# A change to a kernel

A Trainium2 kernel in raw Bass. Each change is traced through the code before it is run; then its result is given, and at the end why.

## The inputs

The reference program's inputs, by name, type and shape:

~~~text
L0_attn_x: float32 [16, 1024, 256]
L0_attn_ln_gamma: float32 [256]
L0_attn_ln_beta: float32 [256]
L0_attn_Wq: float32 [256, 256]
L0_attn_bq: float32 [256]
L0_attn_Wk: float32 [256, 256]
L0_attn_bk: float32 [256]
L0_attn_Wv: float32 [256, 256]
L0_attn_bv: float32 [256]
L0_attn_Wo: float32 [256, 256]
L0_attn_bo: float32 [256]
L0_ffn_combine_weights: float32 [2048, 8]
L0_ffn_top_idx: int32 [512, 8]
L0_ffn_W1: float32 [8, 256, 1024]
L0_ffn_b1: float32 [8, 1024]
L0_ffn_W2: float32 [8, 1024, 256]
L0_ffn_b2: float32 [8, 256]
L0_c: float32 [16, 256]
L0_wmod: float32 [256, 1536]
~~~

## The kernel

This version passes the check below. Parts that the changes do not touch are left out, as marked.

~~~python
from contextlib import ExitStack
import concourse.bass as bass
import numpy as np
from concourse import mybir
F32 = mybir.dt.float32
BF16 = mybir.dt.bfloat16
I32 = mybir.dt.int32
U32 = mybir.dt.uint32
ALU = mybir.AluOpType
ACT = mybir.ActivationFunctionType
AX = mybir.AxisListType
P = 128
HEADS = 16
NG = 4
HG = HEADS // NG
DMA = 16
# ... lines 17 to 21 left out
MASKED = -1.0e30
def wait_apart(eng, sem, value):
    eng.wait_ge(sem, value)
    eng.nop(nofuse=True)
def reuse(eng, sem, value):
    if not isinstance(value, int) or value > 0:
        eng.wait_ge(sem, value)
def split3(eng, link, src, hi, rest, mid, lo):
    link(eng.tensor_copy(hi, src))
    link(eng.tensor_tensor(rest, src, hi, ALU.subtract))
    link(eng.tensor_copy(mid, rest))
    return eng.tensor_tensor(lo, rest, mid, ALU.subtract)
def build(nc, a, out):
    x = a["L0_attn_x"]
    B, L, D = x.shape
    DH = D // HEADS
    T = L // P
    KC = D // P
    ROWS = len(Q_TERMS) * DH
    _, E, = a["L0_ffn_combine_weights"].shape
# ... lines 42 to 51 left out
    q_d = nc.dram_tensor("q_parts", [B, NG, 3, DH * HG, L], BF16, kind="Internal").ap()
    k_d = nc.dram_tensor("k_parts", [B, NG, 3, DH * HG, L], BF16, kind="Internal").ap()
    v_d = nc.dram_tensor("v_ones", [B, NG, P, T * HG * 2 * DH], F32, kind="Internal").ap()
    max_d = nc.dram_tensor("neg_max", [NG, 3, HG * T, P], BF16, kind="Internal").ap()
# ... lines 56 to 58 left out
    with ExitStack() as outer:
        keep = lambda n, s, d: outer.enter_context(nc.sbuf_tensor(n, s, d))
        ident = keep("ident", [P, P], F32)
        mask = keep("mask", [P, 512], F32)
# ... lines 63 to 67 left out
        ps = outer.enter_context(nc.psum_tensor("ps", [P, 8, 512], F32))
        phase0(nc, a, ps, ident, mask, rope, w_all, wo, bias3, ones3, mods_d, bias_d, out_bias_d, b2_d, tok_d)
        phase1(nc, x, ps, ident, rope, w_all, bias3, ones3, mods_d, resid_d, q_d, k_d, v_d)
        phase2(nc, B, L, ps, ident, mask, q_d, k_d, v_d, max_d, att_d)
        phase3(nc, B, L, D, ps, ident, wo, ones3, mods_d, out_bias_d, resid_d, att_d, sum_d, out)
        phase4(nc, a, SB, ps, ident, mask, ones3, mods_d, b2_d, tok_d, sum_d, out)
def phase0(nc, a, ps, ident, mask, rope, w_all, wo, bias3, ones3, mods_d, bias_d, out_bias_d, b2_d, tok_d):
    B, _, D = mods_d.shape
    KC = D // P
    E = tok_d.shape[1] - D
    T = rope.shape[1]
    scale = (D // HEADS) ** -0.5
    with ExitStack() as ctx:
        sb = lambda n, s, d: ctx.enter_context(nc.sbuf_tensor(n, s, d))
        sem = lambda n: ctx.enter_context(nc.semaphore(n))
# ... lines 83 to 118 left out
        loads = [
# ... lines 120 to 130 left out
            (ident[:, :], a["const_ident"]),
            (mask[:, :], a["const_mask"]),
# ... lines 133 to 140 left out
        def _(sp):
            for dst, src in loads:
                sp.dma_start(dst, src).then_inc(loaded, DMA)
            with nc.allow_non_contiguous_dma("one column per contraction chunk"):
                for dst, src in small:
                    sp.dma_start(dst, src).then_inc(loaded, DMA)
# ... lines 147 to 163 left out
        def _(pe):
            pe.wait_ge(loaded, LOADED)
            pe.wait_ge(silu_done, 1)
            for k in range(KC):
                last = pe.transpose(ps[:, 0, k * B:(k + 1) * B], silu[:, k * P:(k + 1) * P], ident[0:B, 0:B])
# ... lines 169 to 181 left out
        def _(dve):
# ... lines 183 to 203 left out
            link(dve.tensor_scalar(sign[:, :, :], gates, 0.0, 2.0, ALU.is_ge, ALU.mult))
# ... lines 205 to 224 left out
def phase1(nc, x, ps, ident, rope, w_all, bias3, ones3, mods_d, resid_d, q_d, k_d, v_d):
    B, L, D = x.shape
    T = L // P
    KC = D // P
    QK = 2 * D
    NV = HG * 2 * (D // HEADS)
    STORES = 2 * 3 * NG
    PS_X, PS_QK, PS_V, PS_T = 0, 2, 4, 6
    with ExitStack() as ctx:
        sb = lambda n, s, d: ctx.enter_context(nc.sbuf_tensor(n, s, d))
        sem = lambda n: ctx.enter_context(nc.semaphore(n))
# ... lines 236 to 263 left out
        ones_set = sem("p1_ones_set")
# ... lines 265 to 286 left out
        def run(eng, front, both, tail):
            front(batch(0, 0))
            both(batch(0, 1), batch(0, 0), first=True)
            both(batch(0, 2), batch(0, 1))
            with eng.Fori(1, B // 2 - 1) as it:
                both(batch(it, 1), batch(it, 0))
                both(batch(it, 2), batch(it, 1))
            last = B // 2 - 1
            both(batch(last, 1), batch(last, 0), more=False)
            both(None, batch(last, 1), more=False)
            tail(batch(last, 1))
        @block.sync
        def _(sp):
            def load(bt):
                b, half, p = bt
                reuse(sp, r_done, b * T - T)
                reuse(sp, h_done, b * T - T)
# ... lines 304 to 310 left out
            def store(bt):
# ... lines 312 to 317 left out
                for which, dst in enumerate((q_d, k_d)):
                    for g in range(NG):
                        for part in range(3):
                            sp.dma_start(dst[b, g, part],
                                         stage[64 * (g % 2):64 * (g % 2) + 64, p, part, 2 * which + g // 2, :]) \
                              .then_inc(stage_stored[p], DMA)
            def step(it, n, loads=True):
                store_residual(batch(it, n + 1))
                if loads:
                    load(batch(it, n + 3))
                store(batch(it, n))
# ... lines 329 to 332 left out
            step(0, 0)
            step(0, 1)
            with sp.Fori(1, B // 2 - 2) as it:
                step(it, 0)
                step(it, 1)
            step(B // 2 - 2, 0)
            step(B // 2 - 2, 1, loads=False)
            step(B // 2 - 1, 0, loads=False)
# ... lines 341 to 346 left out
        def _(dve):
# ... lines 348 to 379 left out
            def front_xn(bt):
# ... lines 381 to 384 left out
                reuse(dve, xt_done, b * T - T)
# ... lines 386 to 388 left out
            def rotate(bt, t):
# ... lines 390 to 392 left out
                reuse(dve, rope_done, b * T + t - 1)
                view = lambda y: y.rearrange("p (x i e) -> p x i e", i=8, e=2)
                cs = rope[:, t, :].rearrange("p (s i e) -> p s i e", s=2, e=2)
                tab = lambda s_: cs[:, s_:s_ + 1].to_broadcast([P, 32, 8, 2])
# ... lines 397 to 400 left out
                reuse(dve, qt_done, b * T + t - 1)
                src = lambda y: y[:, s, :].rearrange("p (a h i e) -> p a h i e", a=8, h=HG, e=2)
                dst = qr[:, s, :].rearrange("p (a i e h) -> p a h i e", a=8, h=HG, e=2)
                for e in range(2):
                    ins = dve.tensor_tensor(dst[:, :, :, :, e], src(m1)[:, :, :, :, e], src(m2)[:, :, :, :, 1 - e],
                                            ALU.add)
                ins.then_inc(rope_done, 1)
            def take_rest(bt, t):
# ... lines 409 to 411 left out
                reuse(dve, lo_done, b * T + t - 1)
# ... lines 413 to 415 left out
            def both(fr, bk, first=False, more=True):
                if fr is not None:
                    invert_x(fr)
                for t in range(T):
                    rotate(bk, t)
                    if fr is not None and 1 <= t <= 4:
                        take_h(fr, [2 * t - 2, 2 * t - 1])
                    if fr is not None and t == 5:
# ... lines 424 to 430 left out
                    elif not first:
                        take_rest(before(bk), T - 1)
                    if fr is not None and t == 6:
# ... lines 434 to 447 left out
            run(dve, front, both, lambda bk: take_rest(bk, T - 1))
        @block.scalar
        def _(act):
            def root(bt, which, ag, ready, done):
                b, half, p = bt
                reuse(act, rsh_done if which else rsx_done, b)
                act.wait_ge(ready, b + 1)
                nc.scalar.activation(sd[:, which, :], ag[:, p, :, 1], ACT.Sqrt, bias=eps[:, :]).then_inc(done, 1)
            def front(bt, tiles):
                b, half, p = bt
                if 0 in tiles:
                    act.wait_ge(statx, b + 1)
                    reuse(act, r_mul, b * T - T)
# ... lines 461 to 463 left out
            def copy_x(bt, t):
                b, half, p = bt
                act.wait_ge(xt_done, b * T + t + 1)
                reuse(act, v_done, b * T + t - 1)
                nc.scalar.copy(x_t[:, t % 2], ps[:, PS_X + t % 2, 0:D].rearrange("p (k n) -> p k n", k=KC)) \
                  .then_inc(xt_copied, 1)
            def copy_v(bt, t):
                b, half, p = bt
                act.wait_ge(v_done, b * T + t + 1)
                if t == 0:
                    reuse(act, v_stored[p], half * (DMA * NG))
                dst = v_st[:, p, :, t, :].rearrange("p g (h n) -> p g h n", h=HG)[:, :, :, 0:D // HEADS]
                nc.scalar.copy(dst, ps[:, PS_V + t % 2, 0:D].rearrange("p (g h n) -> p g h n", g=NG, h=HG)) \
                  .then_inc(v_copied, 1)
            def high(bt, t):
                b, half, p = bt
                act.wait_ge(qt_done, b * T + t + 1)
                if t == 0:
                    reuse(act, stage_stored[p], half * (DMA * STORES))
                nc.scalar.copy(stage[:, p, 0, :, t * P:(t + 1) * P],
                               ps[:, PS_T + t % 2, :].rearrange("p (a n) -> p a n", a=4)).then_inc(hi_done, 1)
            def middle(bt, t):
                b, half, p = bt
                act.wait_ge(rest_done, b * T + t + 1)
                nc.scalar.copy(stage[:, p, 1, :, t * P:(t + 1) * P],
                               rest[:, t % 2, :].rearrange("p (a n) -> p a n", a=4)).then_inc(mid_done, 1)
            def both(fr, bk, first=False, more=True):
                if first:
                    copy_x(bk, 0)
                for t in range(T):
# ... lines 494 to 496 left out
                    if fr is not None and t < 4:
# ... lines 498 to 500 left out
                    elif not first:
# ... lines 502 to 504 left out
                    elif not first:
                        middle(before(bk), T + t - 2)
                    if fr is not None and t == 5:
                        root(fr, 1, agh, agh_done, sdh_done)
                if fr is not None:
# ... lines 510 to 512 left out
            def alone(fr):
                act.wait_ge(ones_set, 1)
# ... lines 515 to 522 left out
            run(act, alone, both, tail)
        @block.gpsimd
        def _(pool):
            def scaled(bt, t):
                b, half, p = bt
                if t == 0:
                    pool.wait_ge(mod_in[p], half * DMA + DMA)
                    reuse(pool, xn_done, b * T - T)
# ... lines 531 to 534 left out
            def residual(bt, t):
                b, half, p = bt
                if t == 0:
                    reuse(pool, r_stored[p], half * DMA)
# ... lines 539 to 548 left out
                for t in range(T):
                    scaled(fr, t)
                for t in range(T):
                    residual(fr, t)
            def both(fr, bk, first=False, more=True):
                for t in range(T):
                    if t >= 2:
                        low(bk, t - 2)
                    elif not first:
                        low(before(bk), T + t - 2)
                    if fr is not None:
                        for u in (2 * (t % 4), 2 * (t % 4) + 1):
                            (scaled if t < 4 else residual)(fr, u)
            def tail(bk):
                low(bk, T - 2)
                low(bk, T - 1)
            pool.memset(v_st[:, :, :, :, :], 1.0).then_inc(ones_set, 1)
            run(pool, front, both, tail)
        @block.tensor
        def _(pe):
            def turn_x(bt, t):
                b, half, p = bt
                pe.wait_ge(xn_done, b * T + t + 1)
                reuse(pe, xt_copied, b * T + t - 1)
                for k in range(KC):
                    ins = pe.transpose(ps[:, PS_X + t % 2, k * P:(k + 1) * P], xn[:, p, t, k * P:(k + 1) * P], ident[:, :])
                ins.then_inc(xt_done, 1)
            def project(bt, t):
                b, half, p = bt
                pe.wait_ge(xt_copied, b * T + t + 1)
                reuse(pe, rope_mul, b * T + t - 1)
                for bank, lo, hi, done in ((PS_QK + t % 2, 0, QK, qk_done), (PS_V + t % 2, QK, 3 * D, v_done)):
                    if bank >= PS_V:
                        reuse(pe, v_copied, b * T + t - 1)
                    o = ps[:, bank, 0:hi - lo]
                    pe.matmul(o, ones3[:, :], bias3[:, lo:hi], start=True, stop=False)
                    for k in range(KC):
                        ins = pe.matmul(o, x_t[:, t % 2, k, :], w_all[:, k, lo:hi], start=False, stop=(k == KC - 1))
                    ins.then_inc(done, 1)
            def turn_qk(bt, t):
                b, half, p = bt
                pe.wait_ge(rope_done, b * T + t + 1)
                reuse(pe, rest_done, b * T + t - 1)
                for j in range(4):
                    ins = pe.transpose(ps[:, PS_T + t % 2, j * P:(j + 1) * P], qr[:, t % 2, j * P:(j + 1) * P], ident[:, :])
                ins.then_inc(qt_done, 1)
            def both(fr, bk, first=False, more=True):
                if first:
                    turn_x(bk, 0)
                for t in range(T):
                    if t + 1 < T:
                        turn_x(bk, t + 1)
                    project(bk, t)
                    if t >= 1:
                        turn_qk(bk, t - 1)
                    elif not first:
                        turn_qk(before(bk), T - 1)
                if fr is not None:
                    turn_x(fr, 0)
            run(pe, lambda fr: None, both, lambda bk: turn_qk(bk, T - 1))
def phase2(nc, B, L, ps, ident, mask, q_d, k_d, v_d, max_d, att_d):
    T = L // P
    DH = q_d.shape[3] // HG
    ROWS = len(Q_TERMS) * DH
    AUG = ROWS + 3
    HALF = L // 2
    PIECES = []
    for c in range(2):
        block = lambda j, at: (j, at, max(j * P, c * HALF), (c + 1) * HALF - max(j * P, c * HALF))
        PIECES += [(c, [block(j, 0)]) for j in range(4 * c + 1)]
        PIECES += [(c, [block(4 * c + 1, 0), block(4 * c + 3, 384)]), (c, [block(4 * c + 2, 0)])]
    diag = lambda piece: piece[1][0][0] >= 4 * piece[0]
    width = lambda piece: sum(w for _, _, _, w in piece[1])
    NPC = len(PIECES)
    NEXP = NPC * HG
    cut = lambda pieces: sum(len(p[1]) for p in pieces if diag(p))
    NSEL = cut(PIECES)
    LAG = 2
    FIRST_HALF = 3
    RING = 5
# ... lines 629 to 647 stand in the diff
    assert NS % 2 == 0 and len(FILLS) <= NEXP
    NLD = 9
    PS_A, PS_B, PS_O = 0, 4, 7
    BANKS = 3
    UNITS = NG
    AHEAD = 2
    with ExitStack() as ctx:
        sb = lambda n, s, d: ctx.enter_context(nc.sbuf_tensor(n, s, d))
        sem = lambda n: ctx.enter_context(nc.semaphore(n))
        many = lambda n, k: [sem(f"{n}{i}") for i in range(k)]
        q = sb("q_rows", [P, UNITS, HG, L], BF16)
# ... lines 659 to 673 stand in the diff
        m_hi, m_left, m_mid = sem("p2_m_hi"), sem("p2_m_left"), sem("p2_m_mid")
        m_parts, m_saved = sem("p2_m_parts"), sem("p2_m_saved")
        b_ready, exp_done, sel_done = sem("p2_b_ready"), sem("p2_exp"), sem("p2_sel")
        pv_done, o_copied = sem("p2_pv"), sem("p2_o_copied")
        o_stored = many("p2_o_stored", 2)
        block = ctx.enter_context(nc.Block())
        LAST = B - 1
        def unit(b, n):
            return b + n // NG, n % NG, b * NG + n
        def prior(un):
            b, g, u = un
# ... lines 685 to 690 stand in the diff
        def steps(eng, prologue, step, epilogue=lambda: None):
            prologue()
            for n in range(NG):
                step(unit(0, n), unit(0, n + AHEAD))
            with eng.Fori(1, LAST) as b:
                for n in range(NG):
                    step(unit(b, n), unit(b, n + AHEAD))
            for n in range(NG):
                step(unit(LAST, n), unit(LAST, n + AHEAD) if n + AHEAD < NG else None)
            epilogue()
        @block.sync
        def _(sp):
            def load(un):
                b, g, u = un
                row = lambda d, part, n: d[b, g, part:part + n].rearrange("s (d h) t -> (s d) h t", h=HG)
                for dst, src in (
                    (q[0:48, g], row(q_d, 0, 3)), (q[48:80, g], row(q_d, 0, 2)), (q[80:96, g], row(q_d, 0, 1)),
                    (k[0:16, g], row(k_d, 0, 1)), (k[16:32, g], row(k_d, 0, 1)), (k[32:48, g], row(k_d, 0, 1)),
                    (k[48:64, g], row(k_d, 1, 1)), (k[64:80, g], row(k_d, 1, 1)), (k[80:96, g], row(k_d, 2, 1)),
                ):
                    sp.dma_start(dst, src).then_inc(qk_in[g], DMA)
                sp.dma_start(v[:, g].rearrange("p t h n -> p (t h n)"), v_d[b, g]).then_inc(v_in[g], DMA)
            def maxima(un):
                b, g, u = un
                sp.wait_ge(m_parts, u + 1)
                sp.dma_start(max_d[g].rearrange("s r n -> r s n"), m3[:, g % 2]).then_inc(m_saved, DMA)
                sp.wait_ge(m_saved, u * DMA + DMA)
                sp.dma_start(q[ROWS:AUG, g].rearrange("s h t -> s (h t)"), max_d[g].rearrange("s r n -> s (r n)")) \
                  .then_inc(m_in[g], DMA)
            def store(un, c):
                b, g, u = un
                wait_apart(sp, o_copied, u * 2 + c + 1)
                sp.dma_start(att_d[b, g, :, c * HALF:(c + 1) * HALF], o_sb[:, c, :]).then_inc(o_stored[c], DMA)
            def prologue():
                for n in range(UNITS):
                    load(unit(0, n))
                maxima(unit(0, 0))
            def step(un, ahead):
                b, g, u = un
                final = isinstance(b, int) and b == LAST
                if not (isinstance(b, int) and b == 0 and g == 0):
                    was = prior(un)
                    if not (final and g):
                        wait_apart(sp, pv_done, was[2] * NPC + NPC)
                        load(unit(was[0], was[1] + NG))
                    store(was, 1)
                if not (final and g == NG - 1):
                    maxima(unit(b, g + 1))
                store(un, 0)
            def epilogue():
                store(unit(LAST, NG - 1), 1)
                for c in range(2):
                    sp.wait_ge(o_stored[c], B * NG * DMA)
            steps(sp, prologue, step, epilogue)
        @block.gpsimd
        def _(pool):
            def select(un, i):
                b, g, u = un
                wait_apart(pool, exp_done, u * NEXP + (i + 1) * HG)
                for _, at, _, _ in PIECES[i][1]:
                    own = prob[:, (g * NPC + i) % RING, :, at:at + P]
                    pool.affine_select(out=own, in_=own, compare_op=ALU.is_ge, fill=0.0, base=0,
                                       pattern=[[0, HG], [1, P]], channel_multiplier=-1).then_inc(sel_done, 1)
            def parts(un):
                b, g, u = un
                rest = m_rest[:, g % 2, :]
                wait_apart(pool, m_left, u + 1)
# ... lines 758 to 767 stand in the diff
                    parts(unit(LAST, NG - 1))
# ... lines 769 to 783 stand in the diff
                dve.wait_ge(turned, u + 1)
                reuse(dve, m_saved, u * DMA - DMA)
                dve.tensor_scalar(hi, src, -1.0, None, ALU.mult).then_inc(m_hi, 1)
                dve.wait_ge(m_hi, u + 1)
                dve.scalar_tensor_tensor(m_rest[:, g % 2, :], src, -1.0, hi, ALU.mult, ALU.subtract).then_inc(m_left, 1)
# ... lines 789 to 800 stand in the diff
                else:
# ... lines 802 to 835 stand in the diff
                for h in range(HG):
                    n = i * HG + h
                    act.wait_ge(b_ready, u * NEXP + n + 1)
                    if h == 0:
# ... lines 840 to 858 stand in the diff
                b, g, u = un
                s, half = FILLS[n]
                at = PS_A + 2 * (s % 2) + half
                if n == 0:
# ... lines 863 to 885 stand in the diff
                b, g, u = un
                pe.wait_ge(max_done, u + 1)
                pe.transpose(ps[0:HG * T, PS_A + 2 * (TURN % 2), 0:P], mx[:, g % 2].rearrange("p h t -> p (h t)"),
                             ident[:, :]).then_inc(turned, 1)
            def scores_for_exp(un, i, h):
                b, g, u = un
                n = i * HG + h
                if n == 0:
                    pe.wait_ge(m_in[g], b * DMA + DMA)
                reuse(pe, exp_done, earlier(u, g, n, NEXP))
                for j, at, q0, w in PIECES[i][1]:
                    ins = pe.matmul(ps[:, PS_B + bank(g, n), at:at + w], k[0:AUG, g, h, j * P:(j + 1) * P],
                                    q[0:AUG, g, h, q0:q0 + w], start=True, stop=True)
                ins.then_inc(b_ready, 1)
            def weigh(un, i):
                b, g, u = un
                c, blocks = PIECES[i]
                if i == 0:
                    pe.wait_ge(v_in[g], b * DMA + DMA)
                    reuse(pe, o_copied, u * 2)
                if i == FIRST_HALF:
                    pe.wait_ge(o_copied, u * 2 + 1)
                pe.wait_ge(exp_done, u * NEXP + (i + 1) * HG)
                if diag(PIECES[i]):
                    pe.wait_ge(sel_done, u * NSEL + cut(PIECES[:i + 1]))
                for j, at, q0, w in blocks:
                    for h in range(HG):
                        col = q0 - c * HALF
                        ins = pe.matmul(ps[32 * h:32 * h + 32, PS_O, col:col + w], v[:, g, j, h, :],
                                        prob[:, (g * NPC + i) % RING, h, at:at + w],
# ... lines 916 to 922 stand in the diff
                pe.wait_ge(ones_set, NG)
            def step(un, ahead, first=False):
                for i in range(NPC):
                    for h in range(HG):
                        scores_for_exp(un, i, h)
                        n = i * HG + h
                        if ahead is not None and n < len(FILLS):
                            fill(ahead, n)
                        if ahead is None and un[1] == NG - AHEAD and n == 4:
                            pe.wait_ge(a_free, B * NG * NR)
                            turn_max(unit(LAST, NG - 1))
                    if i >= LAG:
                        weigh(un, i - LAG)
                    elif not first:
                        weigh(prior(un), NPC + i - LAG)
            prologue()
            for n in range(NG):
                step(unit(0, n), unit(0, n + AHEAD), first=(n == 0))
            with pe.Fori(1, LAST) as b:
                for n in range(NG):
                    step(unit(b, n), unit(b, n + AHEAD))
            for n in range(NG):
                step(unit(LAST, n), unit(LAST, n + AHEAD) if n + AHEAD < NG else None)
            for i in range(NPC - LAG, NPC):
                weigh(unit(LAST, NG - 1), i)
def phase3(nc, B, L, D, ps, ident, wo, ones3, mods_d, out_bias_d, resid_d, att_d, sum_d, out):
    T = L // P
    KC = D // P
    DH = D // HEADS
    SB = (sum_d.shape[0] - P) // L
    PS_A, PS_T, PS_C = 0, 2, 4
    with ExitStack() as ctx:
        sb = lambda n, s, d: ctx.enter_context(nc.sbuf_tensor(n, s, d))
        sem = lambda n: ctx.enter_context(nc.semaphore(n))
        pair = lambda n: (sem(n + "0"), sem(n + "1"))
        att = sb("att_b", [P, 2, NG, L], F32)
        res = sb("res_b", [P, 2, T, D], F32)
        gate = sb("gate_b", [P, 2, D], F32)
        ob = sb("ob_b", [3, 2, D], BF16)
        wg = sb("wg", [P, 2, KC, D], F32)
        rec = sb("rec", [P, 2, HEADS], F32)
        norm = sb("norm", [P, 2, D], F32)
        n_t = sb("n_t", [P, 2, KC, P], F32)
        x2 = sb("x2", [P, 2, T, D], F32)
        att_in, small_in, res_in = pair("p3_att_in"), pair("p3_small_in"), pair("p3_res_in")
        wg_done = sem("p3_wg")
        at_done, rec_done, norm_done = sem("p3_at"), sem("p3_rec"), sem("p3_norm")
        nt_done, nt_copied = sem("p3_nt"), sem("p3_nt_copied")
        c_done, x2_done = sem("p3_c"), sem("p3_x2")
        stored = pair("p3_stored")
        block = ctx.enter_context(nc.Block())
        def loop(eng, work):
            for p in range(2):
                work(p, 0, p)
            with eng.Fori(1, B // 2) as it:
                for p in range(2):
                    work(it * 2 + p, it, p)
        def load(sp, b, p):
            sp.dma_start(att[:, p], att_d[b].rearrange("g p t -> p g t")).then_inc(att_in[p], DMA)
            sp.dma_start(res[:, p], resid_d[b]).then_inc(res_in[p], DMA)
            sp.dma_start(gate[:, p], mods_d[b, M_GA, :].partition_broadcast(P)).then_inc(small_in[p], DMA)
            sp.dma_start(ob[:, p], out_bias_d[b]).then_inc(small_in[p], DMA)
        @block.sync
        def _(sp):
            def store(b, p, dst):
                sp.wait_ge(x2_done, b * T + T)
                sp.dma_start(dst.rearrange("(t p) d -> p t d", p=P), x2[:, p]).then_inc(stored[p], DMA)
            load(sp, 0, 0)
            load(sp, 1, 1)
            for p in range(2):
                store(p, p, sum_d[p * L:(p + 1) * L] if p < SB else out[p])
                load(sp, p + 2, p)
            with sp.Fori(1, B // 2 - 1) as it:
                for p in range(2):
                    store(it * 2 + p, p, out[it * 2 + p])
                    load(sp, it * 2 + p + 2, p)
            for p in range(2):
                store(B - 2 + p, p, out[B - 2 + p])
            for p in range(2):
                sp.wait_ge(stored[p], DMA * (B // 2))
        @block.vector
        def _(dve):
            def work(b, half, p):
                dve.wait_ge(small_in[p], half * (2 * DMA) + 2 * DMA)
                reuse(dve, stored[p], half * DMA)
# ... lines 1008 to 1011 left out
                for t in range(T + 2):
                    if t < T:
                        s = t % 2
                        dve.wait_ge(at_done, b * T + t + 1)
                        heads = ps[:, PS_A + s, :].rearrange("p (h n) -> p h n", h=HEADS)
# ... lines 1017 to 1019 left out
                        reuse(dve, nt_done, b * T + t - 1)
                        dve.tensor_tensor(norm[:, s, :].rearrange("p (h n) -> p h n", h=HEADS), heads[:, :, 0:DH],
                                          rec[:, s, :].rearrange("p (h o) -> p h o", o=1).to_broadcast([P, HEADS, DH]),
# ... lines 1023 to 1030 left out
        def _(act):
            def work(b, half, p):
                for t in range(T):
                    act.wait_ge(nt_done, b * T + t + 1)
                    reuse(act, c_done, b * T + t - 1)
                    nc.scalar.copy(n_t[:, t % 2], ps[:, PS_T + t % 2, 0:D].rearrange("p (k n) -> p k n", k=KC)) \
# ... lines 1037 to 1039 left out
        def _(pe):
            def work(b, half, p):
                pe.wait_ge(att_in[p], half * DMA + DMA)
                for t in range(T + 2):
                    s = t % 2
                    if t < T:
                        reuse(pe, norm_done, b * T + t - 1)
                        for g in range(NG):
                            ins = pe.transpose(ps[:, PS_A + s, g * P:(g + 1) * P], att[:, p, g, t * P:(t + 1) * P],
                                               ident[:, :])
                        ins.then_inc(at_done, 1)
                    if 1 <= t <= T:
                        r = t - 1
                        pe.wait_ge(norm_done, b * T + r + 1)
                        reuse(pe, nt_copied, b * T + r - 1)
                        for k in range(KC):
                            ins = pe.transpose(ps[:, PS_T + r % 2, k * P:(k + 1) * P],
                                               norm[:, r % 2, k * P:(k + 1) * P], ident[:, :])
                        ins.then_inc(nt_done, 1)
                    if t >= 2:
# ... lines 1060 to 1063 left out
                        reuse(pe, x2_done, b * T + r - 1)
# ... lines 1065 to 1070 left out
def phase4(nc, a, SB, ps, ident, mask, ones3, mods_d, b2_d, tok_d, sum_d, out):
    SEL, W = tok_d.shape
    D = mods_d.shape[2]
    E = W - D
    C = a["L0_ffn_top_idx"].shape[0]
    FF = a["L0_ffn_W1"].shape[2]
    KC, CT, FT, NT = D // P, C // P, FF // P, SEL // P
# ... lines 1078 to 1081 left out
    with ExitStack() as ctx:
        sb = lambda n, s, d: ctx.enter_context(nc.sbuf_tensor(n, s, d))
        sem = lambda n: ctx.enter_context(nc.semaphore(n))
# ... lines 1085 to 1105 left out
        first = sb("first", [P, E * CT], F32)
        later = sb("later", [P, P], F32)
        same = sb("same", [P, 2, CT, P], F32)
# ... lines 1109 to 1137 left out
        def _(sp):
# ... lines 1139 to 1142 left out
            with nc.allow_non_contiguous_dma("a few indices per row"):
# ... lines 1144 to 1165 left out
        def _(pool):
# ... lines 1167 to 1185 left out
            for i, n in enumerate(range(BY_DVE, NT)):
# ... lines 1187 to 1201 left out
        def _(dve):
# ... lines 1203 to 1226 left out
            dve.tensor_scalar(later[:, :], mask[:, 384:512], 0.0, None, ALU.is_lt).then_inc(chain, 1)
# ... lines 1228 to 1230 left out
            dve.tensor_scalar(second[:, :], idxf[:, :], float(SEL // SB), None, ALU.is_ge).then_inc(chain, 1)
            dve.tensor_scalar(first[:, :], idxf[:, :], float(SEL // SB), None, ALU.is_lt).then_inc(chain, 1)
# ... lines 1233 to 1235 left out
            def repeats(e):
                own = slice(e * CT, (e + 1) * CT)
# ... lines 1238 to 1240 left out
                dve.tensor_tensor(same[:, e % 2], ps[:, PS_I, :].rearrange("p (c n) -> p c n", c=CT),
                                  idxf[:, own].rearrange("p (c o) -> p c o", o=1).to_broadcast([P, CT, P]),
                                  ALU.is_equal).then_inc(same_done, 1)
                dve.wait_ge(same_done, e + 1)
                dve.tensor_tensor(twice[:, :, :], same[:, e % 2],
                                  later[:, :].rearrange("p (o n) -> p o n", o=1).to_broadcast([P, CT, P]),
                                  ALU.mult).then_inc(twice_done, 1)
                dve.wait_ge(twice_done, e + 1)
                dve.tensor_reduce(again[:, own], twice[:, :, :], AX.X, ALU.max).then_inc(dest_chain, 1)
# ... lines 1250 to 1252 left out
                dve.tensor_tensor(again[:, own], again[:, own], away[:, own], ALU.mult).then_inc(dest_chain, 1)
                dve.wait_ge(dest_chain, 3 * e + 2)
                dve.tensor_tensor(again[:, own], again[:, own], idxf[:, own], ALU.add).then_inc(dest_chain, 1)
                dve.wait_ge(dest_chain, 3 * e + 3)
                dve.tensor_copy(dest[:, own], again[:, own]).then_inc(dest_done, 1)
            def gate_rows(n):
# ... lines 1259 to 1263 left out
                dve.scalar_tensor_tensor(gate[:, n % 2, :], mods[:, 0, 2, :], first[:, n:n + 1], gate1[:, n % 2, :],
# ... lines 1265 to 1285 left out
        def _(act):
# ... lines 1287 to 1289 left out
            def take(n):
# ... lines 1291 to 1293 left out
                nc.scalar.copy(ys[:, n % YR, :], ps[:, PS_S, 0:D]).then_inc(s_copied, 1)
# ... lines 1295 to 1308 left out
        def _(pe):
            pe.wait_ge(loaded, DMA * NLOAD)
            pe.transpose(ps[:, PS_S, 0:E * FT], b1r[:, :], ident[0:E * FT, 0:E * FT]).then_inc(b1_done, 1)
            def turn(e):
                pe.wait_ge(g_in[e % 2], DMA * CT * (e // 2 + 1))
                for c in range(CT):
# ... lines 1315 to 1317 left out
                    for k in range(KC):
                        ins = pe.transpose(ps[:, PS_X + c % 2, k * P:(k + 1) * P], gx[:, e % 2, c, k * P:(k + 1) * P],
                                           ident[:, :])
                    ins.then_inc(gt_done, 1)
            def spread(e):
# ... lines 1323 to 1326 left out
                for c in range(CT):
                    n = e * CT + c
                    ins = pe.transpose(ps[:, PS_I, c * P:(c + 1) * P], idxf[:, n:n + 1].to_broadcast([P, P]), ident[:, :])
# ... lines 1330 to 1371 left out
def constants(L, DH, SEL):
# ... lines 1373 to 1378 left out
    return {
        "const_ident": np.eye(P, dtype=f),
        "const_mask": np.where(rel > 0, f(MASKED), f(0)).astype(f),
# ... lines 1382 to 1384 left out
def kernel(**inputs):
# ... lines 1386 to 1393 left out
    B, L, D = arrays['L0_attn_x'].shape
# ... lines 1395 to 1401 left out
~~~

## The check

Each version is built for the chip and then run in the instruction-level simulator with its race detector on. The run must end, and the outputs must be finite and agree with the reference within bounds. A version can fail by a data race, a semaphore race, a deadlock, NaN or inf, wrong values, a read of memory that it has not written, or a refusal by the build. The simulator fills memory that was never written with NaN and refuses most reads of bytes that still belong to an earlier tile.

## Change 1, to the kernel above

~~~diff
--- before.py
+++ after.py
@@ -629,19 +629,22 @@
     both_banks = lambda i, k0, w: [[[(h, i, 0, k0, w)], [(h + 1, i, 0, k0, w)]] for h in range(0, HG, 2)]
     four = lambda i, k0: [(h, i, h * P, k0, P) for h in range(HG)]
     pairs = lambda i, k0: [[(h, i, (h % 2) * 256, k0, 256) for h in (n, n + 1)] for n in range(0, HG, 2)]
-    SLOTS = [[four(0, 0), four(4, HALF)], pairs(1, 0)]
-    for i in (2, 3):
-        SLOTS += both_banks(i, 0, (i + 1) * P)
+    own = lambda i: four(i, i * P)
+    D_AT = (5, 11, 15, 19)
+    ND = len(D_AT)
+    TURN = 4
+    SLOTS = [[four(1, 0), four(5, HALF)], pairs(2, 0)] + both_banks(3, 0, 3 * P)
     for i in range(4, T):
         SLOTS += both_banks(i, 0, HALF)
-    SLOTS += [pairs(5, HALF)]
-    for i in (6, 7):
-        SLOTS += both_banks(i, HALF, (i - 3) * P)
-    TURN = 4
+    SLOTS += [pairs(6, HALF)] + both_banks(7, HALF, 3 * P)
     SLOTS.insert(TURN, None)
+    for n, s in enumerate(D_AT):
+        SLOTS.insert(s, [own(2 * n), own(2 * n + 1)])
     NS = len(SLOTS)
-    NR = NS - 1
-    real = lambda s: s - (s > TURN)
+    NA = NS - 1
+    NR = NA - ND
+    ready = lambda s: s + 1 - (s > TURN)
+    taken = lambda s: ready(s) - sum(d < s for d in D_AT)
     FILLS = []
     for s, slot in enumerate(SLOTS):
         FILLS += [(s, 0), (s, 1)]
@@ -659,15 +662,17 @@
         k = sb("k_rows", [P, UNITS, HG, L], BF16)
         v = sb("v_rows", [P, UNITS, T, HG, 2 * DH], F32)
         prob = sb("prob", [P, RING, HG, 512], F32)
-        unit_b = sb("unit_b", [P, P], BF16)
-        mask_b = sb("mask_b", [P, P], BF16)
+        dg = sb("dg", [P, 2, 2, HG, P], F32)
+        mxd = sb("mxd", [P, 2, HG, T], F32)
+        mxn = sb("mxn", [P, 2, HG, T], F32)
         mx = sb("mx", [P, 2, HG, T], F32)
         mx0 = sb("mx0", [P, 2, HG, 4], F32)
         m_rest = sb("m_rest", [HG * T, 2, P], F32)
         m3 = sb("m3", [HG * T, 2, 3, P], BF16)
         o_sb = sb("o_sb", [P, 2, HALF], F32)
         qk_in, v_in, m_in = many("p2_qk_in", UNITS), many("p2_v_in", UNITS), many("p2_m_in", UNITS)
-        ones_set, consts = sem("p2_ones_set"), sem("p2_consts")
+        ones_set, low_set = sem("p2_ones_set"), sem("p2_low_set")
+        d_copied, d_masked, d_free, joined = sem("p2_d_copied"), sem("p2_d_masked"), sem("p2_d_free"), sem("p2_joined")
         a_ready, a_free = sem("p2_a_ready"), sem("p2_a_free")
         turned = sem("p2_turned")
         max_done = sem("p2_max_done")
@@ -685,6 +690,8 @@
             return (b, g - 1, u - 1) if g else (b - 1, NG - 1, u - 1)
         def bank(g, n):
             return (n + g) % BANKS
+        def opens(un):
+            return isinstance(un[2], int) and un[2] == 0
         def earlier(u, g, n, per):
             return u * per + (n + 1 - BANKS if g or n else 0)
         assert NEXP % BANKS == 1
@@ -758,10 +765,18 @@
                 pool.tensor_copy(m3[:, g % 2, 1, :], rest).then_inc(m_mid, 1)
                 pool.wait_ge(m_mid, u + 1)
                 pool.tensor_tensor(m3[:, g % 2, 2, :], rest, m3[:, g % 2, 1, :], ALU.subtract).then_inc(m_parts, 1)
+            def select_max(un, n):
+                b, g, u = un
+                wait_apart(pool, d_copied, u * ND + n + 1)
+                both = dg[:, n % 2].rearrange("p t h k -> p (t h) k")
+                pool.affine_select(out=both, in_=both, compare_op=ALU.is_ge, fill=MASKED, base=0,
+                                   pattern=[[0, 2 * HG], [-1, P]], channel_multiplier=1).then_inc(d_masked, 1)
             def step(un, ahead):
                 for i in range(NPC):
                     if diag(PIECES[i]):
                         select(un, i)
+                    if ahead is not None and 2 * i + 1 in D_AT:
+                        select_max(ahead, D_AT.index(2 * i + 1))
                     if i == 3 and ahead is not None:
                         parts(prior(ahead))
                 if ahead is None and un[1] == NG - AHEAD:
@@ -769,15 +784,28 @@
             def prologue():
                 for g in range(NG):
                     pool.memset(k[ROWS:P, g], 1.0).then_inc(ones_set, 1)
-                parts(unit(0, 0))
+                pool.wait_ge(ones_set, NG)
+                for n in range(AHEAD):
+                    for d in range(ND):
+                        select_max(unit(0, n), d)
+                    if n == 1:
+                        parts(unit(0, 0))
             steps(pool, prologue, step)
         @block.vector
         def _(dve):
             def finish(un):
                 b, g, u = un
+                m = mx[:, g % 2]
                 dve.wait_ge(a_free, u * NR + NR)
-                late = mx[:, g % 2, :, 4:8]
-                dve.tensor_tensor(late, late, mx0[:, g % 2], ALU.max).then_inc(max_done, 1)
+                dve.wait_ge(d_free, u * ND + ND)
+                dve.tensor_tensor(m, mxd[:, g % 2], mxn[:, g % 2], ALU.max).then_inc(joined, 1)
+                dve.wait_ge(joined, u + 1)
+                dve.tensor_tensor(m[:, :, 4:8], m[:, :, 4:8], mx0[:, g % 2], ALU.max).then_inc(max_done, 1)
+            def copy_out(un, c):
+                b, g, u = un
+                dve.wait_ge(pv_done, u * NPC + (FIRST_HALF if c == 0 else NPC))
+                reuse(dve, o_stored[c], u * DMA)
+                dve.tensor_copy(o_sb[:, c, :], ps[:, PS_O, :]).then_inc(o_copied, 1)
             def negate(un):
                 b, g, u = un
                 hi, src = m3[:, g % 2, 0, :], ps[0:HG * T, PS_A + 2 * (TURN % 2), 0:P]
@@ -789,12 +817,12 @@
             def largest(un, s):
                 b, g, u = un
                 at = PS_A + 2 * (s % 2)
-                dve.wait_ge(a_ready, u * NR + real(s) + 1)
+                dve.wait_ge(a_ready, u * NA + ready(s))
                 (h, i, col, k0, w), per = SLOTS[s][0][0], len(SLOTS[s][0])
-                m = mx[:, g % 2]
+                m = mxn[:, g % 2]
                 if per == 4:
                     src = ps[:, at:at + 2, :].rearrange("p b (r n) -> p b r n", r=4)
-                    dst = m[:, :, 0:8:4].rearrange("p h t -> p t h")
+                    dst = m[:, :, 1:8:4].rearrange("p h t -> p t h")
                 elif per == 2:
                     src = ps[:, at:at + 2, :].rearrange("p b (r n) -> p (b r) n", r=2)
                     dst = m[:, :, i]
@@ -802,34 +830,54 @@
                     src = ps[:, at:at + 2, 0:w]
                     dst = mx0[:, g % 2, h:h + 2, i - 4] if i >= 4 and k0 == 0 else m[:, h:h + 2, i]
                 dve.tensor_reduce(dst, src, AX.X, ALU.max).then_inc(a_free, 1)
-            def whole(un, first=False):
+            def largest_own(un, n):
+                b, g, u = un
+                dve.wait_ge(d_masked, u * ND + n + 1)
+                dst = mxd[:, g % 2, :, 2 * n:2 * n + 2].rearrange("p h t -> p t h")
+                dve.tensor_reduce(dst, dg[:, n % 2], AX.X, ALU.max).then_inc(d_free, 1)
+            def whole(un, now=None, first=False):
                 for s in range(NS):
+                    if now is not None and s == 2 * LAG and not opens(now):
+                        copy_out(prior(now), 1)
+                    if now is not None and s == 2 * (LAG + FIRST_HALF):
+                        copy_out(now, 0)
+                    if un is None:
+                        continue
+                    if s - 2 in D_AT:
+                        largest_own(un, D_AT.index(s - 2))
+                    if s == 1 and not first:
+                        largest_own(prior(un), ND - 1)
                     if s == 2 and not first:
                         finish(prior(un))
-                    if s != TURN:
+                    if s == TURN:
+                        if not first:
+                            negate(prior(un))
+                    elif s not in D_AT:
                         largest(un, s)
-                    elif not first:
-                        negate(prior(un))
             def prologue():
                 for n in range(AHEAD):
                     whole(unit(0, n), first=(n == 0))
             def step(un, ahead):
-                if ahead is not None:
-                    whole(ahead)
-                elif un[1] == NG - AHEAD:
+                if ahead is None and un[1] == NG - AHEAD:
                     final = unit(LAST, NG - 1)
+                    largest_own(final, ND - 1)
                     finish(final)
                     negate(final)
-            dve.tensor_copy(unit_b[:, :], ident[:, :]).then_inc(consts, 1)
-            dve.tensor_copy(mask_b[:, :], mask[:, 384:512]).then_inc(consts, 1)
-            steps(dve, prologue, step)
+                whole(ahead, now=un)
+            def epilogue():
+                copy_out(unit(LAST, NG - 1), 1)
+            for n in range(2):
+                dve.memset(mxn[:, n, :, 0:8:4], MASKED).then_inc(low_set, 1)
+            dve.wait_ge(low_set, 2)
+            steps(dve, prologue, step, epilogue)
         @block.scalar
         def _(act):
-            def copy_out(un, c):
-                b, g, u = un
-                act.wait_ge(pv_done, u * NPC + (FIRST_HALF if c == 0 else NPC))
-                reuse(act, o_stored[c], u * DMA)
-                nc.scalar.copy(o_sb[:, c, :], ps[:, PS_O, :]).then_inc(o_copied, 1)
+            def take_own(un, n):
+                b, g, u = un
+                act.wait_ge(a_ready, u * NA + ready(D_AT[n]))
+                reuse(act, d_free, u * ND + n - 1)
+                src = ps[:, PS_A + 2 * (D_AT[n] % 2):PS_A + 2 * (D_AT[n] % 2) + 2, :]
+                nc.scalar.copy(dg[:, n % 2].rearrange("p t h k -> p t (h k)"), src).then_inc(d_copied, 1)
             def exp(un, i):
                 b, g, u = un
                 w = width(PIECES[i])
@@ -840,19 +888,16 @@
                         reuse(act, pv_done, u * NPC + i - RING + 1)
                     src = ps[:, PS_B + bank(g, n), 0:w]
                     nc.scalar.activation(prob[:, (g * NPC + i) % RING, h, 0:w], src, ACT.Exp).then_inc(exp_done, 1)
-            def step(un, ahead, first=False):
+            def step(un, ahead):
                 for i in range(NPC):
-                    if i == LAG and not first:
-                        copy_out(prior(un), 1)
-                    if i == LAG + FIRST_HALF:
-                        copy_out(un, 0)
                     exp(un, i)
-            for n in range(NG):
-                step(unit(0, n), None, first=(n == 0))
-            with act.Fori(1, B) as b:
-                for n in range(NG):
-                    step(unit(b, n), None)
-            copy_out(unit(LAST, NG - 1), 1)
+                    if ahead is not None and 2 * i + 1 in D_AT:
+                        take_own(ahead, D_AT.index(2 * i + 1))
+            def prologue():
+                for n in range(AHEAD):
+                    for d in range(ND):
+                        take_own(unit(0, n), d)
+            steps(act, prologue, step)
         @block.tensor
         def _(pe):
             def fill(un, n, first=False):
@@ -863,23 +908,23 @@
                     pe.wait_ge(qk_in[g], b * (DMA * NLD) + DMA * NLD)
                 if s == TURN:
                     if not first and half == 0:
-                        pe.wait_ge(a_free, u * NR + s - 1)
+                        pe.wait_ge(a_free, u * NR + taken(s - 2))
                         turn_max(prior(un))
                     return
                 if half == 0 and s - 2 == TURN:
                     reuse(pe, m_left, u)
+                elif half == 0 and s >= 2 and s - 2 in D_AT:
+                    pe.wait_ge(d_copied, u * ND + D_AT.index(s - 2) + 1)
+                elif half == 0 and s >= 2:
+                    pe.wait_ge(a_free, u * NR + taken(s - 2))
+                elif half == 0 and s - 2 + NS in D_AT:
+                    reuse(pe, d_copied, u * ND - ND + D_AT.index(s - 2 + NS) + 1)
                 elif half == 0:
-                    reuse(pe, a_free, u * NR + (real(s - 2) + 1 if s >= 2 else s - 1))
+                    reuse(pe, a_free, u * NR - NR + taken(s - 2 + NS))
                 todo = SLOTS[s][half]
                 for r, (h, i, col, k0, w) in enumerate(todo):
                     ins = pe.matmul(ps[:, at, col:col + w], q[0:ROWS, g, h, i * P:(i + 1) * P],
                                     k[0:ROWS, g, h, k0:k0 + w], start=(r == 0), stop=True, skip_group_check=True)
-                h, i, col, k0, w = todo[0]
-                if k0 + w == (i + 1) * P:
-                    per = len(todo)
-                    own = ps[:, at, :].rearrange("p (r n) -> p r n", r=per)[:, :, w - P:w]
-                    ins = pe.matmul(own, unit_b[:, :], mask_b[:, :].rearrange("p (o n) -> p o n", o=1)
-                                    .to_broadcast([P, per, P]), start=False, stop=True, skip_group_check=True)
                 if half == 1:
                     ins.then_inc(a_ready, 1)
             def turn_max(un):
@@ -916,7 +961,6 @@
                                         start=(j == 0), stop=(i in (FIRST_HALF - 1, NPC - 1)), skip_group_check=True)
                 ins.then_inc(pv_done, 1)
             def prologue():
-                pe.wait_ge(consts, 2)
                 for n in range(AHEAD):
                     for f in range(len(FILLS)):
                         fill(unit(0, n), f, first=(n == 0))
~~~

### Trace

1. Hunks in order.
 - Slot table: four own-block slots at D_AT = (5, 11, 15, 19), plus NA, NR, `ready` and `taken`.
 - Buffers: `unit_b` and `mask_b` go; `dg`, `mxd`, `mxn` and five semaphores come.
 - `opens` is new.
 - Pool: `select_max` in the step and the prologue.
 - Vector: `finish` in two ops; `copy_out` of bank 7 arrives; `largest` writes `mxn`; `largest_own`, new `whole`, epilogue, memset of `mxn`.
 - Scalar: `copy_out` leaves, `take_own` enters, and its loop becomes `steps`.
 - Tensor: new waits in `fill`, the mask matmul goes, the `consts` wait goes.

2. Shapes. `o = ps[:, bank, 0:hi - lo]` with hi-lo = 2D fits one bank at D = 256, so DH = 16 and ROWS = 96. HALF 512 gives T = 8. PIECES has 3 + 7 = 10 entries, so NPC = 10 and NEXP = 40. SLOTS: 1 + 1 + 2 + 8 + 1 + 2 = 15, plus None at 4 gives 16, plus four gives 20. The last insert is at 19 into a list of length 19, so it appends. FILLS has 40 entries, and both asserts hold. NA = 19, NR = 15.

3. Coverage of keys. Row 0: own only. Row 1: keys 0-127. Row 2: 0-255. Row 3: 0-383. Rows 4-7: 0-511. Row 5 adds 512-639, row 6 adds 512-767, row 7 adds 512-895. Each own block adds the diagonal. Are all `mxn` columns written? Columns 0 and 4 come from the memset `0:8:4`, 1 and 5 from the four-slot through `1:8:4`, 2 and 6 from pairs, 3 and 7 from bank slots. Row 4's earlier keys go to `mx0`, index 0. `mxd` gets columns 2n and 2n+1 for n = 0..3. Nothing stays NaN.

4. Counts. `ready(5)` = 5: slots 0-3 and 5. `taken(6)` = 6-1 = 5: slots 0-3 and 6. `taken(18)` = 18-3 = 15 = NR. Slot 0 of unit u waits a_free for u*15, exactly all of the previous unit. Slot 1 waits d_copied for 4u-4+4 = 4u, the own slot at 19. Slots 7, 13 and 17 wait d_copied for 4u+1, +2, +3. All own slots are odd, banks 2 and 3, which is what `take_own` reads.

5. Does slot 6 of unit 0 overwrite banks 0-1 while slot 2 is being reduced? `reuse(pe, m_left, u)` is skipped at u = 0. Slot 5, earlier on the same queue, waited for a_free 4, which includes slot 2. For u = 1 the extra m_left wait needs `negate(unit 0)`, issued at s = 4 of `whole(unit 1)`. The turn at slot 4 waits `taken(2)` = 3, so bank 0 is free when the transpose writes it.

6. Own path. Each bank gets four matmuls with start only on r == 0 and disjoint columns; the Trainium skill's page on PSUM says the first clears the bank's bits and later writes to clear columns overwrite. Scalar copies to `dg[n%2]` after a_ready and after d_free 4u+n-1, which is entry n-2's reduction; ND = 4 keeps the parity. That reduction waited d_masked, so Pool was done too. The select keeps p-k >= 0, query row against key column, the right triangle for these scores. `dg[:, n % 2]` is [P,2,4,128], reduced to [P,2,4], matching the `p t h` destination. Pool touches only SBUF, so PSUM is not at issue.

7. Same-engine reads. `finish` waits a_free 15u+15 and d_free 4u+4, then `joined` between writing `m` and rereading `m[:, :, 4:8]`. The Vector page of the Trainium skill says such a read needs a semaphore; `dve.wait_ge(joined, u + 1)` supplies it. `mx` reuse two units on: `negate(u)` had waited `turned`. The memset is closed by low_set 2. `mx0` is read by the second op and rewritten two units on; `negate(u)` waits `turned`, which follows max_done, so that read is complete.

8. Bank 7 moved from Scalar to Vector. Unit u's first half: pv_done 10u+3 is met after PE piece 4, slots up to 9 filled. Vector copies at s = 10, having consumed slots up to 9. PE needs o_copied 2u+1 only at the end of piece 5. Second half: `weigh(prior, 9)` is issued at piece 1's end, slots up to 3 filled; Vector copies at s = 4; PE first needs it at `weigh(un, 0)`, the end of piece 2. Could fill 8, the turn, block that? It needs a_free for slot 2 and max_done, both issued at s = 2 or earlier, so there is no cycle. The copy's o_stored wait concerns the previous unit's store, already reachable on the sync queue. `opens` skips only unit 0.

9. Middle trip, deadlock hunt. Scalar after exp piece 2 waits slot 5, filled at n = 11; PE's score 15 needs exp 12, after that copy. Slot 5 itself waits only slot 3. Slot 7 at n = 14 waits d_copied; score 14 needs only exps to 11. Slot 13 at n = 26 needs exps to 23, then the copy. Vector s = 7, 13, 17 wait Pool, whose selects at pieces 2, 5, 7 follow the Scalar copies. Slot 19's mask is reduced at s = 1 of the next unit, before `finish` at s = 2. Exp piece 8 needs pv 4, `weigh(3)`, which needs Vector s = 10; nothing before s = 10 needs piece 8.

10. Prologue. Scalar's entries 2 and 3 need d_free 1 and 2, from s = 7 and 13. Unit 1's entry 0 needs 3 (s = 17), entry 1 needs 4 (s = 1 of unit 1). Pool does `parts(unit 0)` after all of unit 1's masks; Vector and PE need only m_left from negate, so no cycle forms.

11. Last trips. At LAST, n = 2, Vector does `largest_own(final, 3)`, finish, negate; PE supplies the turn at n == 4 after a_free B*NG*15. `whole(None, now=un)` still runs both copies, and the epilogue does the last one. Scalar's `steps` passes None for the last two, matching Vector and Pool.

12. Space: `dg` adds 8192 bytes and the maxima 512. With q and k 65536, v 16384 and prob 40960, phase 2 is near 140 KiB, far below 208 KiB. `unit_b`, `mask_b` and `consts` have no remaining reader in printed lines.

13. Weighing. The riskiest new access is PE's write of slots 7, 13, 17 and the next unit's slot 1 into banks 2-3 that Scalar reads; the d_copied waits close it. Next is bank 7 on Vector, closed by pv_done and o_copied. No fault was found, so the forecast is a pass, with a small remainder for the unseen lines.

Verdict before the run: it passes the check (chance of passing: 88 in 100).

### Result

The version passed the check. It also gave the right result on a Trainium2 chip.

## Why change 1 passed

A near version failed with a data race:

~~~text
RaceCondition: Serialization hazard (Pool instruction with Q7 core 0 writing SBUF partitions 96-111 then Pool instruction with Q7 core 6 writing SBUF partitions 96-111): the earlier instruction is Pool instruction #650 and engine Pool is only synchronized with Pool instructions through #646 when the current instruction issues; two Q7 cores both reading, or both writing, the same 16 SBUF partitions at the same time can corrupt data and hang the Pool engine (seen on trn2 hardware). Make the Pool engine wait for the earlier instruction's completion before it issues the current one.
Earlier instruction:
[cut]
~~~

From that version to this one:

~~~diff
--- before.py
+++ after.py
@@ -785,4 +785,5 @@
                 for g in range(NG):
                     pool.memset(k[ROWS:P, g], 1.0).then_inc(ones_set, 1)
+                pool.wait_ge(ones_set, NG)
                 for n in range(AHEAD):
                     for d in range(ND):
~~~

The easiest break is in Pool's phase 2 prologue. `pool.memset(k[ROWS:P, g], 1.0)` starts at partition 96, and Q7 cores are counted from the operand's start, so core 0 writes partitions 96-111. The newly added `select_max` works in place on `dg` from partition 0, where core 6 writes 96-111. The bytes differ, but the rule, from the message, forbids two cores writing the same 16 partitions at once. The Trainium skill's GPSIMD page adds that consecutive Pool instructions are no barrier between cores.

`wait_apart(pool, d_copied, ...)` orders the select behind Scalar's copy and PE's fills, not behind the memsets. PE's `pe.wait_ge(ones_set, NG)` stands after the first prologue fills. `pool.wait_ge(ones_set, NG)` closes the gap: four memsets each add 1, and the wait asks for 4. The near version differs only by lacking this line. Its message names core 0 then core 6 on 96-111, with Pool synchronized through #646 and not #650. That #650 is the last memset and the later one the first `select_max` is likely.

Before the change, `parts` came next and starts at partition 0 with 32 rows, clear of 96. The later `select` waited on `exp_done`, which follows PE's own `ones_set` wait.

The trace in hindsight. The slot counts, semaphore values and byte totals recount correctly. The forecast of a pass rested on steps 4, 6, 8 and 9, which close the PSUM bank handovers, the moved copies and the waiting cycles. The main gap is an omission: step 1 lists Pool's prologue without `pool.wait_ge(ones_set, NG)`, step 10 covers that prologue only for cycles, and step 13 ranks banks 2-3 as riskiest. No step compares the start partitions of neighbouring Pool instructions, the place where the near version failed. Step 2 inferred D = 256, and step 12 relied on printed lines for the removed buffers' readers; the pass settles the doubt about unseen readers.

To carry over. When a change places a Pool compute instruction soon after another with a different start partition, count the Q7 cores from each start and, where different cores meet on the same 16 partitions, find the wait on the earlier one's completion, even if the buffers differ.
